# A change to a kernel

A Trainium2 kernel in raw Bass for eight cores. Each change is traced through the code before it is run; then its result is given, and at the end why.

## The inputs

From the reference program:

~~~python
kernel_name = 'mk_recurrent_d1_jaxref_1024_5a69b7'
def setup_inputs(seed: int = 0):
    np.random.seed(seed)
    _w = jnp.asarray
    def _L0_attn_setup():
        import jax, jax.numpy as jnp
        import numpy as np
        N_EMBD = 1024
        N_HEAD = 16
        HEAD_DIM = N_EMBD // N_HEAD
        LATENT_DIM = N_EMBD // 2
        B, T = (4, 2048)
        key = jax.random.key(seed)
        ks = jax.random.split(key, 5)
        def init(k, fan_in, fan_out):
            bound = 1.0 / np.sqrt(fan_in)
            return jax.random.uniform(k, (fan_in, fan_out), jnp.float32, -bound, bound)
        return {'x': jax.random.normal(ks[0], (B, T, N_EMBD), jnp.float32), 'Wc_down': init(ks[1], N_EMBD, LATENT_DIM), 'Wq_up': init(ks[2], LATENT_DIM, N_EMBD), 'Wkv_up': init(ks[3], LATENT_DIM, 2 * HEAD_DIM), 'Wc_proj': init(ks[4], N_EMBD, N_EMBD)}
    _L0_attn_in = _L0_attn_setup()
    def _L0_ffn_setup():
        import jax, jax.numpy as jnp
        import numpy as np
        DIM = 1024
        HIDDEN = 3072
        SCALE = 1.0 / 127.0
        def _dequant(w_int, dtype):
            return w_int.astype(dtype) * jnp.asarray(SCALE, dtype)
        key = jax.random.key(seed)
        k_x, k_g, k_u, k_d = jax.random.split(key, 4)
        x = jax.random.normal(k_x, (4, 2048, DIM), dtype=jnp.float32)
        w_gate = jax.random.randint(k_g, (HIDDEN, DIM), -127, 128, dtype=jnp.int32)
        w_up = jax.random.randint(k_u, (HIDDEN, DIM), -127, 128, dtype=jnp.int32)
        w_down = jax.random.randint(k_d, (DIM, HIDDEN), -127, 128, dtype=jnp.int32)
        return {'x': x, 'w_gate': w_gate, 'w_up': w_up, 'w_down': w_down}
    _L0_ffn_in = _L0_ffn_setup()
    _d = {
        "L0_attn_x": _L0_attn_in["x"],
        "L0_attn_Wc_down": _L0_attn_in["Wc_down"],
        "L0_attn_Wq_up": _L0_attn_in["Wq_up"],
        "L0_attn_Wkv_up": _L0_attn_in["Wkv_up"],
        "L0_attn_Wc_proj": _L0_attn_in["Wc_proj"],
        "L0_ffn_w_gate": _L0_ffn_in["w_gate"],
        "L0_ffn_w_up": _L0_ffn_in["w_up"],
        "L0_ffn_w_down": _L0_ffn_in["w_down"],
    }
    _x0 = _d["L0_attn_x"]
    _d["L0_attn_x"] = jax.random.normal(jax.random.fold_in(jax.random.key(seed), 1), (2, 8192, 1024), dtype=_x0.dtype)
    del _x0
    return _d
~~~

## The kernel

This version passes the check below. Parts that the changes do not touch are left out, as marked.

~~~python
from collections import deque
from contextlib import ExitStack
import numpy as np
import ml_dtypes
import concourse.bass as bass
import concourse.mybir as mybir
from concourse.bass_utils import run_bass_kernel_spmd
F32 = mybir.dt.float32
BF16 = mybir.dt.bfloat16
I32 = mybir.dt.int32
AF = mybir.ActivationFunctionType
ALU = mybir.AluOpType
AX = mybir.AxisListType
MAGIC = 0x5F3759DF
SIG = 1.0 / 127.0
EPS = 1e-5
T = 8192
D = 1024
NH = 16
HD = 64
LAT = 512
FH = 3072
NG = T // 512
DK = D // 128
LK = LAT // 128
FM = FH // 128
OWN = NG * 128
NP = NH // 2
VW = 66
NBLK = NG // 4
XR = 4
WR = 3
DR = 11
PR = 6
NPASS = 4
LB = NG - 4
PRO = 4
SCALE3 = 0.25 * SIG ** 3
INF = 1e18
class Tok:
    __slots__ = ("sem", "val", "t")
    def __init__(self, sem, val, t):
        self.sem = sem
        self.val = val
        self.t = t
class Prog:
    RATE = {"sync": 250.0, "gpsimd": 170.0}
    LAT = {"tensor": 150.0, "vector": 110.0, "scalar": 200.0, "gpsimd": 150.0}
    def __init__(self, nc, es):
        self.nc = nc
        self.es = es
        self.items = {}
        self.sems = {}
        self.only_pe = {}
        self.T = {"tensor": 0.0, "vector": 0.0, "scalar": 0.0, "gpsimd": 0.0, "sync": 0.0}
        self.dma_t = {"sync": 0.0, "gpsimd": 0.0}
    def sem(self, name):
        if name not in self.sems:
            self.sems[name] = [self.es.enter_context(self.nc.semaphore(name)), 0, 0.0]
        return self.sems[name]
    def op(self, engine, emit, waits=(), inc=None, cost=0.0, dma=0):
        tok = None
        handle = None
        by = 0
        ws = [t for t in waits if t is not None]
        t = self.T[engine]
        for w in ws:
            t = max(t, w.t)
        t += cost
        self.T[engine] = t
        if dma:
            self.dma_t[engine] = max(self.dma_t[engine], t) + dma / self.RATE[engine]
            t = self.dma_t[engine] + 4500.0
        else:
            t += self.LAT.get(engine, 0.0)
        if inc is not None:
            ent = self.sem(inc)
            by = 16 if dma else 1
            ent[1] += by
            ent[2] = t
            handle = ent[0]
            tok = Tok(handle, ent[1], t)
            self.only_pe[id(handle)] = self.only_pe.get(id(handle), True) and engine == "tensor"
        self.items.setdefault(engine, []).append((emit, ws, handle, by))
        return tok
    def total(self, name):
        ent = self.sem(name)
        return Tok(ent[0], ent[1], ent[2])
    def emit(self, block):
        def body_of(name, ops):
            def body(eng):
                seen = {}
                for emit, ws, handle, by in ops:
                    need = {}
                    for t in ws:
                        k = id(t.sem)
                        if k not in need or need[k][1] < t.val:
                            need[k] = (t.sem, t.val)
                    for k, (sem, val) in need.items():
                        if seen.get(k, 0) >= val:
                            continue
                        seen[k] = val
                        if name == "tensor" and self.only_pe.get(k):
                            continue
                        eng.wait_ge(sem, val)
                    ins = emit(eng)
                    if handle is not None:
                        ins.then_inc(handle, by)
            return body
        for name, ops in self.items.items():
            getattr(block, name)(body_of(name, ops))
def build_program():
    nc = bass.Bass("TRN2", target_bir_lowering=False, dynamic_dma_scratch_size=8192)
    xb_d = nc.dram_tensor("xb", [T, D], F32, kind="ExternalInput")
    xo_d = nc.dram_tensor("xo", [OWN, D], F32, kind="ExternalInput")
    wc_d = nc.dram_tensor("wc", [D, LAT], F32, kind="ExternalInput")
    wq_d = nc.dram_tensor("wq", [LAT, D], F32, kind="ExternalInput")
    wkv_d = nc.dram_tensor("wkv", [LAT, 2 * HD], F32, kind="ExternalInput")
    wproj_d = nc.dram_tensor("wproj", [D, D], F32, kind="ExternalInput")
    wgu_d = nc.dram_tensor("wgu", [FM, 128, 2 * D], I32, kind="ExternalInput")
    wd_d = nc.dram_tensor("wd", [24, 128, 1024], I32, kind="ExternalInput")
    ident_d = nc.dram_tensor("ident", [128, 128], BF16, kind="ExternalInput")
    halves_d = nc.dram_tensor("halves", [128, 256], BF16, kind="ExternalInput")
    mask_d = nc.dram_tensor("mask", [128, 256], BF16, kind="ExternalInput")
    out_d = nc.dram_tensor("out", [OWN, D], F32, kind="ExternalOutput")
    wgub_d = nc.dram_tensor("wgub", [FM, 128, 2 * D], BF16, kind="Internal")
    wdb_d = nc.dram_tensor("wdb", [24, 128, 1024], BF16, kind="Internal")
    own_d = nc.dram_tensor("ownx", [NG, 128, D], BF16, kind="Internal")
    s_d = nc.dram_tensor("s_spill", [NG, 128, D], BF16, kind="Internal")
    es = ExitStack()
    def sbuf(n, s, d):
        return es.enter_context(nc.sbuf_tensor(n, s, d))
    wc_sb = sbuf("wc_sb", [128, DK, LAT], BF16)
    wq_sb = sbuf("wq_sb", [128, LK, D], BF16)
# ... lines 135 to 141 left out
    kT = sbuf("kT", [128, T], BF16)
    vaug = sbuf("vaug", [128, T // 128, VW], BF16)
# ... lines 144 to 148 left out
    latT = sbuf("latT", [128, LK, 128], BF16)
    sq_sb = sbuf("sq_sb", [128, D], BF16)
    ksq_sb = sbuf("ksq_sb", [128, 512], BF16)
    qT = sbuf("qT", [128, 2, NP, 128], BF16)
# ... lines 153 to 183 left out
    ps = es.enter_context(nc.psum_tensor("ps", [128, 4096], F32))
    AVB = 6
    def bank(b):
        return ps[:, b * 512:(b + 1) * 512]
    def bank16(b):
        return bank(b).bitcast(BF16)
    with es:
        p = Prog(nc, es)
        def MM(out, lhsT, rhs, start, stop, waits=(), tok=False, shared=False, cost=None):
            if cost is None:
                cost = max(29.0, rhs_cols(rhs) / 2.4 + 2)
            return p.op("tensor", lambda e: e.matmul(out, lhsT, rhs, start=start, stop=stop,
                                                     skip_group_check=shared),
                        waits, "pe" if tok else None, cost)
        def rhs_cols(ap):
            n = 1
            for d in ap.shape[1:]:
                n *= d
            return n
        def TP(out, in_, waits=(), tok=False):
            return p.op("tensor", lambda e: e.transpose(out, in_, ident_sb[:, :]),
                        waits, "pe" if tok else None, 56.0)
        def V(cost, emit, waits=()):
            return p.op("vector", emit, waits, "v", cost)
        def A(cost, emit, waits=()):
            return p.op("scalar", emit, waits, "a", cost)
        def P(cost, emit, waits=()):
            return p.op("gpsimd", emit, waits, "g", cost)
        def DMA(dst, src, sem, kb, waits=(), engine="sync"):
            return p.op(engine, lambda e: e.dma_start(dst, src), waits, sem,
                        60.0 if engine == "sync" else 1000.0, kb * 1024)
        def now():
            return p.T["tensor"]
        def ready(*toks):
            t = 0.0
            for k in toks:
                if k is None:
                    return INF
                t = max(t, k.t)
            return t
        h_free = []
        wd_free = [None] * DR
        x_tok = {}
        x_free = {}
        def x_place(j):
            if j < 4:
                return j
            return j if j < 11 else (j - 11) % XR
        def x_tile(j):
            q = x_place(j)
            if q < 4:
                return xt[:, q, :]
            return wdr_x[:, (q - 4) * D:(q - 3) * D] if q < 8 else h_x[:, (q - 8) * D:(q - 7) * D]
        def load_x(j):
            q = x_place(j)
            x_tok[j] = DMA(x_tile(j), xb_d[j * 128:(j + 1) * 128, :], f"x{q}", 512, [x_free.get(q)])
        load_x(0)
        load_x(1)
        t_id = DMA(ident_sb[:, :], ident_d[:, :], "c_id", 32)
        t_wc = DMA(wc_sb[:, :, :], wc_d.ap().rearrange("(k p) l -> p k l", p=128), "w_c", 2048, engine="gpsimd")
        t_wkv = DMA(wkv_v, wkv_d.ap().rearrange("(k p) n -> p k n", p=128), "w_kv", 256, engine="gpsimd")
        load_x(2)
        load_x(3)
        t_hv = DMA(halves_sb[:, :], halves_d[:, :], "c_hv", 64)
        t_mk = DMA(mask_sb[:, :], mask_d[:, :], "c_mk", 64)
        t_wq = DMA(wq_sb[:, :, :], wq_d.ap().rearrange("(k p) m -> p k m", p=128), "w_q", 2048, engine="gpsimd")
        for j in range(4, 11):
            load_x(j)
        P(200, lambda e: e.memset(ones_sb[:, :], 1.0))
        P(300, lambda e: e.memset(vaug[:, :, HD:VW], 1.0))
        P(1500, lambda e: e.memset(p_dg[:, :, :], 0.0))
        t_cst = P(100, lambda e: e.memset(kmx[:, 0:1], 0.0))
        A(1300, lambda e: e.preload_act_table(AF.Exp))
        free_banks = {4: [], 5: [], 7: []}
        def bank_t():
            if not free_banks:
                return INF
            return min(ready(*f) for f in free_banks.values())
        def take():
            b = min(free_banks, key=lambda k: ready(*free_banks[k]))
            return b, free_banks.pop(b)
        def give(b, toks):
            free_banks[b] = toks
        teff_tok = []
        def gen_teff():
            cp = []
            for q in range(4):
                yield lambda: max(ready(t_wc, t_id), bank_t())
                b, fr = take()
                dst = bank16(b)
                for i in range(8):
                    k, lc = 2 * q + i // 4, i % 4
                    mm = TP(dst[:, i * 128:(i + 1) * 128], wc_sb[:, k, lc * 128:(lc + 1) * 128],
                            [t_wc, t_id] + fr if i == 0 else [], tok=(i == 7))
                src4 = dst.rearrange("p (k l c) -> p l k c", k=2, l=4)
                dst4 = wct_v[:, :, 2 * q * 128:(2 * q + 2) * 128].rearrange("p l (k c) -> p l k c", k=2)
                if q % 2:
                    ev = V(690, lambda e, dst4=dst4, src4=src4: e.tensor_copy(dst4, src4), [mm])
                else:
                    ev = A(930, lambda e, dst4=dst4, src4=src4: e.activation(dst4, src4, AF.Copy), [mm])
                give(b, [ev])
                cp.append(ev)
            for hf in range(2):
                yield lambda: max(ready(t_wkv, *cp), bank_t())
                b, fr = take()
                for m4 in range(4):
                    m = 4 * hf + m4
                    for k in range(LK):
                        mm = MM(bank(b)[:, m4 * 128:(m4 + 1) * 128], wct_v[:, k, m * 128:(m + 1) * 128],
                                wkv_v[:, k, :], k == 0, k == LK - 1,
                                cp + [t_wkv] + fr if m4 == 0 and k == 0 else [], tok=(m4 == 3 and k == LK - 1))
                tf_v = bank(b).rearrange("p (k n) -> p k n", k=4)
                ms = slice(4 * hf, 4 * hf + 4)
                for out, col in ((teffk[:, ms, 0:64], 0), (teffk[:, ms, 64:128], 0), (teffv[:, ms, :], 64)):
                    src = tf_v[:, :, col:col + 64]
                    if hf == 0:
                        ev = A(400, lambda e, out=out, src=src: e.activation(out, src, AF.Copy), [mm])
                    else:
                        ev = V(430, lambda e, out=out, src=src: e.tensor_copy(out, src), [mm])
                give(b, [ev])
                teff_tok.append(ev)
            h_free.append(mm)
        xn_tok = {}
        xn_free = [None] * 4
        nrm_tok = {}
        nw_free = [None, None]
        tp_done = set()
        def ln_tiles(j0, n):
            h = (j0 // 4) % 2
            agg = None
            for j in range(j0, j0 + n):
                xs = x_tile(j)
                s6 = st6[:, j % 8, :]
                yield lambda j=j: ready(x_tok.get(j))
                V(600, lambda e, xs=xs, s6=s6: e.bn_stats(s6[:, 0:6], xs[:, 0:512]),
                  [x_tok[j], nrm_tok.get(j - 8)])
                yield lambda: 0.0
                b2 = V(600, lambda e, xs=xs, s6=s6: e.bn_stats(s6[:, 6:12], xs[:, 512:1024]))
                agg = V(250, lambda e, j=j, s6=s6: e.bn_aggr(mv[:, j % 8, :], s6), [b2])
            yield lambda: 0.0
            js = slice(j0 % 8, j0 % 8 + n)
            c0 = j0 % 4
            v = nw[:, h, 0 + c0:c0 + n]
            y = nw[:, h, 4 + c0:4 + c0 + n]
            t = nw[:, h, 8 + c0:8 + c0 + n]
            yi = y.bitcast(I32)
            a = P(230, lambda e: e.tensor_scalar(v, mv[:, js, 1], EPS, None, ALU.add), [agg])
            a = P(230, lambda e: e.tensor_scalar(yi, v.bitcast(I32), -0.5, float(MAGIC), ALU.mult, ALU.add), [a])
            for it in range(2):
                dst = y if it == 0 else rstd[:, js]
                a = P(230, lambda e: e.tensor_tensor(t, y, y, ALU.mult), [a])
                a = P(230, lambda e: e.tensor_tensor(t, t, v, ALU.mult), [a])
                a = P(230, lambda e: e.tensor_scalar(t, t, -0.5, 1.5, ALU.mult, ALU.add), [a])
                a = P(230, lambda e, dst=dst: e.tensor_tensor(dst, t, y, ALU.mult), [a])
            shared = j0 < 4 * PRO
            if shared:
                a = P(230, lambda e: e.tensor_tensor(t, mv[:, js, 0], rstd[:, js], ALU.mult), [a])
                a = P(230, lambda e: e.tensor_scalar(nmr[:, js], t, -1.0, None, ALU.mult), [a])
            for j in range(j0, j0 + n):
                xs = x_tile(j)
                yield lambda j=j, a=a: ready(a) if j < 4 or j - 4 in tp_done else INF
                if shared:
                    w = A(1150, lambda e, j=j, xs=xs: e.activation(
                        xn[:, j % 4, :], xs, AF.Identity, bias=nmr[:, j % 8:j % 8 + 1],
                        scale=rstd[:, j % 8:j % 8 + 1]), [a, xn_free[j % 4]])
                else:
                    w = V(830, lambda e, j=j, xs=xs: e.tensor_scalar(
                        xn[:, j % 4, :], xs, mv[:, j % 8, 0:1], rstd[:, j % 8:j % 8 + 1],
                        ALU.subtract, ALU.mult), [a, xn_free[j % 4]])
                q = x_place(j)
                xn_tok[j] = nrm_tok[j] = x_free[q] = w
                if 4 <= q < 8:
                    for i in range(DR):
                        wd_free[i] = w
                elif q >= 8:
                    h_free.append(w)
                else:
                    nxt = j + 11 if j < 4 else j + XR
                    if nxt < T // 128:
                        load_x(nxt)
        def ln_all():
            yield from ln_tiles(0, 2)
            yield from ln_tiles(2, 2)
            for g in range(1, NG):
                yield from ln_tiles(4 * g, 4)
        xnT_free = [[]]
        own_free = [[], []]
        own_spill = {}
# ... lines 372 to 374 left out
        xnT_tok = {}
        k_tok = {}
        v_tok = {}
        kmx_tok = {}
        q_tok = {}
        bias_tok = {}
        lat_free = [None]
        sq_free = [None]
        ksq_free = [None]
        qT_free = [None, None]
# ... lines 385 to 387 left out
        def gen_group(g):
            evs = []
            for jj in range(4):
                j = 4 * g + jj
                yield lambda: max(ready(xn_tok.get(j), t_id), bank_t())
                b, fr = take()
                dst = bank16(b)
                for c in range(DK):
                    mm = TP(dst[:, c * 128:(c + 1) * 128], xn[:, j % 4, c * 128:(c + 1) * 128],
                            [xn_tok[j], t_id] + fr if c == 0 else [], tok=(c == DK - 1))
                xn_free[j % 4] = mm
                tp_done.add(j)
                src8 = dst.rearrange("p (k n) -> p k n", k=DK)
                dst8 = xnT[:, :, jj * 128:(jj + 1) * 128]
                if g < PRO:
                    ev = A(930, lambda e, dst8=dst8, src8=src8: e.activation(dst8, src8, AF.Copy),
                           [mm] + xnT_free[0])
                else:
                    ev = V(680, lambda e, dst8=dst8, src8=src8: e.tensor_copy(dst8, src8),
                           [mm] + xnT_free[0])
                give(b, [ev])
                evs.append(ev)
            yield lambda: 0.0 if g < 4 or g - 2 in q_done else INF
            par = g % 2
            src = xnT[:, :, :].rearrange("p k (j r) -> p k j r", r=128)[:, :, :, 0:32]
            dst = own_f[:, g, :, :] if g < 4 else own_st[:, par, :, :]
            oc = P(1300, lambda e: e.tensor_copy(dst.rearrange("p k (j r) -> p k j r", r=32), src),
                   evs + (own_free[par] if g >= 4 else []))
            own_src[g] = dst
            own_tok[g] = oc
            if g >= 4:
                own_spill[g] = DMA(own_d[g, :, :], dst.rearrange("p k n -> p (k n)"), f"os{par}", 256, [oc])
            xnT_tok[g] = evs
            yield lambda: max(ready(*teff_tok, *evs) if len(teff_tok) == 2 else INF, bank_t())
            b, fr = take()
            for k in range(DK):
                mm = MM(bank(b), teffk[:, k, :], xnT[:, k, :], k == 0, k == DK - 1,
                        evs + teff_tok + fr if k == 0 else [], tok=(k == DK - 1))
            kev = V(690, lambda e, b=b: e.tensor_copy(kT[:, g * 512:(g + 1) * 512], bank(b)), [mm])
            give(b, [kev])
            k_tok[g] = kev
            ksq = P(1100, lambda e: e.tensor_tensor(ksq_sb[:, :], kT[:, g * 512:(g + 1) * 512],
                                                   kT[:, g * 512:(g + 1) * 512], ALU.mult), [kev, ksq_free[0]])
            yield lambda: bank_t()
            b, fr = take()
            for jj in range(4):
                for k in range(DK):
                    mm = MM(bank(b)[:, jj * 64:(jj + 1) * 64], xnT[:, k, jj * 128:(jj + 1) * 128],
                            teffv[:, k, :], k == 0, k == DK - 1,
                            fr if jj == 0 and k == 0 else [], tok=(jj == 3 and k == DK - 1))
            vev = V(430, lambda e, b=b: e.tensor_copy(
                vaug[:, 4 * g:4 * g + 4, 0:HD],
                bank(b)[:, 0:256].rearrange("p (j d) -> p j d", j=4)), [mm, t_cst])
            give(b, [vev])
            v_tok[g] = vev
            xnT_free[0] = [mm, oc]
            yield lambda: max(ready(ksq), bank_t())
            b, fr = take()
            mm = MM(bank(b), ones_sb[:, :], ksq_sb[:, :], True, True, [ksq, t_cst] + fr, tok=True)
            ksq_free[0] = mm
            r = V(690, lambda e, b=b: e.reduce_max(kmx[:, g + 1:g + 2], bank(b), axis=AX.X), [mm])
# ... lines 449 to 451 left out
        def gen_q(e):
# ... lines 453 to 457 left out
            for m in range(LK):
                for k in range(DK):
                    mm = MM(bank(b)[:, m * 128:(m + 1) * 128], wc_sb[:, k, m * 128:(m + 1) * 128],
                            own[:, k, :], k == 0, k == DK - 1,
                            [own_tok[e], t_wc] + fr if m == 0 and k == 0 else [],
                            tok=(m == LK - 1 and k == DK - 1))
                if m < LK - 1:
                    yield lambda: 0.0
            if e >= 4:
                own_free[par] = [own_spill[e], mm]
            q_done.add(e)
            lev = V(690, lambda en, b=b: en.tensor_copy(
                latT[:, :, :], bank(b).rearrange("p (k n) -> p k n", k=LK)), [mm, lat_free[0]])
            give(b, [lev])
            qe = None
            for half in range(2):
                yield lambda: max(ready(lev, t_wq), bank_t())
                b, fr = take()
                for m4 in range(4):
                    m = half * 4 + m4
                    for k in range(LK):
                        mm = MM(bank(b)[:, m4 * 128:(m4 + 1) * 128], wq_sb[:, k, m * 128:(m + 1) * 128],
                                latT[:, k, :], k == 0, k == LK - 1,
                                [lev, t_wq] + fr if m4 == 0 and k == 0 else [],
                                tok=(m4 == 3 and k == LK - 1))
                    if m4 == 1:
                        yield lambda: 0.0
                qe = V(690, lambda en, b=b, half=half: en.tensor_copy(
                    qT[:, par, half * 4:half * 4 + 4, :],
                    bank(b).rearrange("p (m n) -> p m n", m=4)), [mm, qT_free[par]])
                give(b, [qe])
            lat_free[0] = mm
            q_tok[e] = qe
            qf = qT[:, par, :, :].rearrange("p m n -> p (m n)")
            sq = P(2200, lambda en: en.tensor_tensor(sq_sb[:, :], qf, qf, ALU.mult), [qe, sq_free[0]])
            red = None
            for half in range(2):
                for o in range(2):
                    yield lambda: max(ready(sq, t_hv), bank_t())
                    b, fr = take()
                    mm = MM(bank(b), halves_sb[:, o * 128:(o + 1) * 128],
                            sq_sb[:, half * 512:(half + 1) * 512], True, True,
                            [sq, t_hv] + fr, tok=True)
                    red = V(690, lambda en, b=b, half=half, o=o: en.reduce_max(
                        bnd[:, par, half * 2 + o:half * 2 + o + 1], bank(b), axis=AX.X),
                        [mm, bnd_free[par]])
# ... lines 504 to 506 left out
            B = bnd[:, par, :]
# ... lines 508 to 531 left out
        gub_tok = {}
        def load_gu(n):
            if n < FM * NBLK:
                m, s = n % FM, n % WR
                dst = wgu[:, s, :, :, :].rearrange("p a k c -> p (a k c)")
                if n < FM:
                    gu_tok[n] = DMA(dst, wgu_d[m, :, :], f"fg{s}", 1024, [gu_free[s], gu_wb[s]], engine="gpsimd")
                else:
                    gu_tok[n] = DMA(dst, wgub_d[m, :, :], f"sg{s}", 512, [gu_free[s], gub_tok[m], gu_wb[s]])
                gu_wb[s] = None
        def keep_gu(n):
            if n < FM:
                s = n % WR
                gub_tok[n] = gu_wb[s] = DMA(wgub_d[n, :, :], wgu[:, s, :, :, :].rearrange("p a k c -> p (a k c)"),
                                            f"gub{s}", 512, [gu_tok[n]])
        def load_wd(n):
            if n < 24 * NBLK:
                c, s = n % 24, n % DR
                dst = wdr[:, s, :, :].rearrange("p a c -> p (a c)")
                if n < 24:
                    wd_tok[n] = DMA(dst, wd_d[c, :, :], f"fd{s}", 512, [wd_free[s], wd_wb[s]], engine="gpsimd")
                else:
                    wd_tok[n] = DMA(dst, wdb_d[c, :, :], f"sd{s}", 256, [wd_free[s], wdb_tok[c], wd_wb[s]])
                wd_wb[s] = None
        def keep_wd(n):
            if n < 24:
                s = n % DR
                wdb_tok[n] = wd_wb[s] = DMA(wdb_d[n, :, :], wdr[:, s, :, :].rearrange("p a c -> p (a c)"),
                                            f"wb{s}", 256, [wd_tok[n]])
# ... lines 561 to 577 left out
        def load_own(b):
            own_f_tok[b] = [DMA(own_f[:, tt, :, :].rearrange("p k n -> p (k n)"), own_d[4 * b + tt, :, :],
                                f"ow{tt}", 256, [own_spill[4 * b + tt], own_f_free[0]]) for tt in range(4)]
        def load_xo(e, nh, r):
            xo_tok[r] = DMA(xo_t[:, r, :], xo_d[e * 128:(e + 1) * 128, nh * 512:(nh + 1) * 512],
                            f"xo{r}", 256, [xo_free[r]])
        def own_ready(b):
            if b == 0:
                return ready(*[own_tok.get(g) for g in range(4)])
            if b not in own_f_tok:
                if all(4 * b + tt in own_spill for tt in range(4)):
                    load_own(b)
                else:
                    return INF
            return ready(*own_f_tok[b])
# ... lines 593 to 719 left out
        def four_t():
            ts = sorted(ready(*f) for f in free_banks.values())
            return ts[3] if len(ts) > 3 else INF
        def fetch(e, nh):
            q = e % 2
            if e < LB and (e, nh) in s_spill and (e, nh) not in fetched and not held[q]:
                held[q] = True
                fetched.add((e, nh))
                si_tok[q] = DMA(s_in[:, q, :], s_d[e, :, nh * 512:(nh + 1) * 512],
                                f"si{q}", 128, [s_spill[(e, nh)], si_free[q]])
                load_xo(e, nh, q)
        def end_ready(e, nh, tt, half):
            if half == 0 and acc_open[tt]:
                return INF
            if half == 1:
                fetch(e, nh)
                if e < LB and (e, nh) not in fetched or LB <= e < NG - 2 and (e, nh) not in s_spill:
                    return INF
            return 0.0
        def down_end(e, nh, tt, acc, bd=None):
# ... lines 740 to 763 left out
            t_free[0] = u1 = V(690, lambda en: en.scalar_tensor_tensor(
                dst, t_sb[:, :], 1.0, sm, ALU.add, ALU.mult),
                [t2, None if direct else own_f_free[0], acc_free[tt] if bd is not None else None])
            acc_free[tt] = u1
            if bd is not None:
                give(bd, [u1])
                ends.popleft()
            if direct:
                u2 = V(690, lambda en: en.scalar_tensor_tensor(av, part, SCALE3, av, ALU.mult, ALU.mult), [u1, t_part])
                over = nu == NU
                o = (V if over else P)(690 if over else 1200, lambda en: en.tensor_tensor(
                    av, av, res, ALU.add), [u2, t_res])
                if e < LB:
                    si_free[r] = u2
                    xo_free[r] = o
                    held[r] = False
                acc_free[tt] = DMA(out_d[e * 128:(e + 1) * 128, nh * 512:(nh + 1) * 512], av,
                                   f"ov{tt}" if over else f"out{tt}", 256, [o], engine="sync" if over else "gpsimd")
            else:
                kept[(e, nh)] = u1
            acc_open[tt] = False
            if tt < 2:
                fetch(e + 2, nh)
        units = []
        for e in range(NG):
            for hg in range(NPASS):
                order = [("full", t) for t in range(0, 4 * e, 2)] + [("dA", 4 * e), ("dB", 4 * e + 2)]
# ... lines 791 to 794 left out
        NU = len(units)
# ... lines 796 to 805 left out
        def p_view(u):
            ring, i = slot_of[u]
            return p_dg[:, i % 2, :] if ring == "d" else p_sb[:, i % PR, :]
        def p_prior(u):
            ring, i = slot_of[u]
            i -= 2 if ring == "d" else PR
            return (True, None) if i < 0 else ((ring, i) in ring_free, ring_free.get((ring, i)))
        def unit_t(u):
            e, hg, kind, t, first, last = units[u]
            if not p_prior(u)[0]:
                return INF
            return max(ready(k_tok.get(t // 4), q_tok.get(e)), ready(bias_tok.get(e)) - 1500.0)
        def emit_scores(us):
            jobs = []
            p.T["tensor"] += 94.0
            for u in us:
                e, hg, kind, t, first, last = units[u]
                par = e % 2
                lo = 64 if kind == "dB" else 0
                w = 128 - lo
                sb, fr = bufs.popleft()
                mm = None
                for tt in range(2):
                    for o in range(2):
                        r0 = 64 * o
                        c0 = (2 * sb + o) * 512 + tt * 2 * w
                        out = ps[:, c0:c0 + 2 * w].rearrange("p (m n) -> p m n", m=2)
                        mm = MM(out, kT[r0:r0 + 64, (t + tt) * 128:(t + tt + 1) * 128],
                                qT[r0:r0 + 64, par, 2 * hg:2 * hg + 2, lo:128], True, True,
                                fr + [k_tok[t // 4], q_tok[e]] if tt == 0 and o == 0 else [],
                                tok=(tt == 1 and o == 1), cost=w / 1.2 if o else 2.0)
                jobs.append((u, sb, mm))
            p.T["tensor"] += 104.0
            for u, sb, mm in jobs:
                e, hg, kind, t, first, last = units[u]
                par = e % 2
                bias = nbias[:, par, hg // 2:hg // 2 + 1]
                dst = p_view(u)
                src = ps[:, sb * 1024:(sb + 1) * 1024]
                cost = 996.0
                if kind == "dB":
                    src = src.rearrange("p (o n) -> p o n", o=2)[:, :, 0:256].rearrange("p o (a n) -> p o a n", n=64)
                    dst = dst.rearrange("p (o a n) -> p o a n", o=2, n=128)[:, :, :, 64:128]
                    cost = 632.0
                ex = A(cost, lambda en, dst=dst, src=src, bias=bias: en.activation(
                    dst, src, AF.Exp, bias=bias, scale=0.125),
                    [mm, p_prior(u)[1], bias_tok[e], t_cst if kind == "dB" else None])
                bufs.append((sb, [ex]))
                if kind != "full":
                    lo = 64 if kind == "dB" else 0
                    mk = p_view(u).rearrange("p (o a n) -> p o a n", o=2, n=128)[:, :, :, lo:lo + 64]
                    ex = V(430, lambda en, mk=mk: en.tensor_tensor(
                        mk, mk, mask_sb[:, :].rearrange("p (a n) -> p a n", n=64).unsqueeze(1)
                        .broadcast_to([128, 2, 4, 64]), ALU.mult), [ex, t_mk])
                p_tok[u] = ex
                if last and hg == NPASS - 1:
                    qT_free[par] = bufs[-1][1][0]
                    slot_done.add(e)
        def av_t(u):
            e, hg, kind, t, first, last = units[u]
            if last and e > 0 and (e - 1, hg // 2) not in epi_done:
                return INF
            return max(ready(p_tok.get(u), v_tok.get(t // 4)), ready(*av_free) if first and u else 0.0)
# ... lines 869 to 922 left out
        def gen_proj(e):
            par = e % 2
            mm = None
            for nh in range(2):
# ... lines 927 to 936 left out
                if (e, nh) in kept:
                    ks = keep[:, e - (NG - 2), nh * 512:(nh + 1) * 512]
                    u2 = V(690, lambda en, b=b, ks=ks: en.scalar_tensor_tensor(
                        ks, bank(b), SCALE3, ks, ALU.mult, ALU.mult), [mm, kept[(e, nh)]])
                    o = V(690, lambda en, ks=ks, nh=nh: en.tensor_tensor(
                        ks, ks, xo_last[:, e - LB, nh * 512:(nh + 1) * 512], ALU.add), [u2, xo_last_tok[e - LB]])
                    DMA(out_d[e * 128:(e + 1) * 128, nh * 512:(nh + 1) * 512], ks, f"out{nh}", 256, [o], engine="gpsimd")
                    give(b, [u2])
                elif e >= LB:
                    s_spill[(e, nh)] = V(690, lambda en, b=b, nh=nh: en.tensor_copy(
                        s_last[:, e - LB, nh * 512:(nh + 1) * 512], bank(b)), [mm, xn_free[e - LB]])
                    give(b, [s_spill[(e, nh)]])
                else:
                    sv = V(690, lambda en, b=b, nh=nh: en.tensor_copy(s_st[:, nh, :], bank(b)), [mm, s_free[nh]])
                    give(b, [sv])
                    s_free[nh] = s_spill[(e, nh)] = DMA(
                        s_d[e, :, nh * 512:(nh + 1) * 512], s_st[:, nh, :], f"sp{nh}", 128, [sv])
            yT_free[par] = mm
            proj_done.add(e)
        class Work:
            def __init__(self, gen):
                self.gen = gen
                self.done = False
                self.at = None
                self.step()
            def step(self):
                try:
                    self.at = next(self.gen)
                except StopIteration:
                    self.done = True
        def groups():
            for g in range(NG):
                yield from gen_group(g)
        def queries():
            for e in range(NG):
                yield from gen_q(e)
        def ffn():
            for b in range(NBLK):
                yield from gen_gu(b)
                for nh in range(2):
                    yield from (gen_down_alone(b, nh) if nu == NU else gen_down(b, nh))
        urgent = deque()
        background = deque()
# ... lines 980 to 982 left out
        nbuf = 2
        def later():
            yield lambda: ready(x_tok.get(8))
            load_gu(0)
            yield lambda: ready(x_tok.get(12))
            load_gu(1)
            load_gu(2)
            t_wp[0] = DMA(wproj_sb[:, :, :], wproj_d.ap().rearrange("(k p) n -> p k n", p=128), "w_p", 4096,
                          engine="gpsimd")
            yield lambda: ready(xn_tok.get(T // 128 - 1))
            for q in range(4):
                xo_last_tok[q] = DMA(xo_last[:, q, :], xo_d[(LB + q) * 128:(LB + q + 1) * 128, :], f"x{q}", 512,
                                     [x_free[q]])
        work = [Work(queries()), Work(gen_teff()), Work(groups())]
        lazy = Work(ffn())
# ... lines 998 to 1011 left out
        while True:
# ... lines 1013 to 1017 left out
            best = None
            def offer(at, what):
                nonlocal best
                if at < INF and (best is None or best[0] > t0) and (best is None or at < best[0]):
                    best = (max(at, t0) if at > t0 else t0, what)
# ... lines 1023 to 1075 left out
                na += 1
            else:
                what.step()
        p.op("sync", lambda en: en.nop(), [p.total(f"{o}{r}") for o in ("out", "ov") for r in range(4)])
        block = es.enter_context(nc.Block())
        p.emit(block)
    return nc
def own_class(i):
    return [i] + [c for c in range(4) if c != i]
def stage_core_inputs(c, x, shared):
    b, i = c // 4, c % 4
    cls = own_class(i)
    xb = x[b].reshape(NG, 4, 32, 4, D)[:, :, :, cls, :].transpose(0, 1, 3, 2, 4)
    xo = x[b].reshape(NG * 128, 4, D)[:, i, :]
    key = (4 * np.arange(32)[None, :] + np.asarray(cls)[:, None]).reshape(128, 1)
# ... lines 1091 to 1098 left out
    def chunks(w):
        return w.T.reshape(DK, 128, FM, 128).transpose(2, 1, 0, 3)
# ... lines 1101 to 1111 left out
def assemble(results):
    out = np.empty((2, NG * 128, 4, D), np.float32)
    for c in range(8):
        b, i = c // 4, c % 4
        out[b, :, i, :] = np.asarray(results[c]["out"])
    return out.reshape(2, T, D)
def kernel(L0_attn_x, L0_attn_Wc_down, L0_attn_Wq_up, L0_attn_Wkv_up,
           L0_attn_Wc_proj, L0_ffn_w_gate, L0_ffn_w_up, L0_ffn_w_down):
    f = lambda a, d: np.ascontiguousarray(np.asarray(a, d))
    x = f(L0_attn_x, np.float32)
    shared = stage_shared(
        f(L0_attn_Wc_down, np.float32), f(L0_attn_Wq_up, np.float32),
        f(L0_attn_Wkv_up, np.float32), f(L0_attn_Wc_proj, np.float32),
        f(L0_ffn_w_gate, np.int32), f(L0_ffn_w_up, np.int32), f(L0_ffn_w_down, np.int32))
    nc = build_program()
    in_maps = [stage_core_inputs(c, x, shared) for c in range(8)]
    res = run_bass_kernel_spmd(nc, in_maps, core_ids=list(range(8)))
    return assemble(res.results)
~~~

## The check

Each version is built for the chip and then run in the instruction-level simulator with its race detector on. The run must end, and the outputs must be finite and agree with the reference within bounds. A version can fail by a data race, a semaphore race, a deadlock, NaN or inf, wrong values, a read of memory that it has not written, or a refusal by the build. The simulator fills memory that was never written with NaN and refuses most reads of bytes that still belong to an earlier tile.

## Change 1, to the kernel above

~~~diff
--- before.py
+++ after.py
@@ -45,6 +45,7 @@
         self.t = t
 class Prog:
     RATE = {"sync": 250.0, "gpsimd": 170.0}
+    FIRST = {"sync": 200.0, "gpsimd": 140.0}
     LAT = {"tensor": 150.0, "vector": 110.0, "scalar": 200.0, "gpsimd": 150.0}
     def __init__(self, nc, es):
         self.nc = nc
@@ -69,8 +70,9 @@
         t += cost
         self.T[engine] = t
         if dma:
-            self.dma_t[engine] = max(self.dma_t[engine], t) + dma / self.RATE[engine]
-            t = self.dma_t[engine] + 4500.0
+            at = max(self.dma_t[engine], t)
+            self.dma_t[engine] = at + dma / (self.RATE if at > 35e3 else self.FIRST)[engine]
+            t = self.dma_t[engine] + (4500.0 if at > 35e3 else 2200.0)
         else:
             t += self.LAT.get(engine, 0.0)
         if inc is not None:
@@ -209,6 +211,18 @@
             return p.op("scalar", emit, waits, "a", cost)
         def P(cost, emit, waits=()):
             return p.op("gpsimd", emit, waits, "g", cost)
+        def on_scalar(ca, cv, waits):
+            w = ready(*[t for t in waits if t is not None])
+            return max(p.T["scalar"], w) + ca + p.LAT["scalar"] < max(p.T["vector"], w) + cv + p.LAT["vector"]
+        def sooner(cv, cg, emit, waits):
+            w = ready(*[t for t in waits if t is not None])
+            tv = max(p.T["vector"], w) + cv + p.LAT["vector"]
+            tg = max(p.T["gpsimd"], w) + cg + p.LAT["gpsimd"]
+            return V(cv, emit, waits) if tv < tg else P(cg, emit, waits)
+        def evict(first, dst, src, waits, ca=600, cv=690):
+            if first and on_scalar(ca, cv, waits):
+                return A(ca, lambda e: e.activation(dst, src, AF.Copy), waits)
+            return V(cv, lambda e: e.tensor_copy(dst, src), waits)
         def DMA(dst, src, sem, kb, waits=(), engine="sync"):
             return p.op(engine, lambda e: e.dma_start(dst, src), waits, sem,
                         60.0 if engine == "sync" else 1000.0, kb * 1024)
@@ -234,9 +248,9 @@
             if q < 4:
                 return xt[:, q, :]
             return wdr_x[:, (q - 4) * D:(q - 3) * D] if q < 8 else h_x[:, (q - 8) * D:(q - 7) * D]
-        def load_x(j):
+        def load_x(j, behind=None):
             q = x_place(j)
-            x_tok[j] = DMA(x_tile(j), xb_d[j * 128:(j + 1) * 128, :], f"x{q}", 512, [x_free.get(q)])
+            x_tok[j] = DMA(x_tile(j), xb_d[j * 128:(j + 1) * 128, :], f"x{q}", 512, [x_free.get(q), behind])
         load_x(0)
         load_x(1)
         t_id = DMA(ident_sb[:, :], ident_d[:, :], "c_id", 32)
@@ -246,9 +260,11 @@
         load_x(3)
         t_hv = DMA(halves_sb[:, :], halves_d[:, :], "c_hv", 64)
         t_mk = DMA(mask_sb[:, :], mask_d[:, :], "c_mk", 64)
-        t_wq = DMA(wq_sb[:, :, :], wq_d.ap().rearrange("(k p) m -> p k m", p=128), "w_q", 2048, engine="gpsimd")
+        wq_v = wq_d.ap().rearrange("(k p) m -> p k m", p=128)
+        t_wqs = [DMA(wq_sb[:, 2 * i:2 * i + 2, :], wq_v[:, 2 * i:2 * i + 2, :], f"w_q{i}", 1024, engine="gpsimd")
+                 for i in range(2)]
         for j in range(4, 11):
-            load_x(j)
+            load_x(j, t_wc)
         P(200, lambda e: e.memset(ones_sb[:, :], 1.0))
         P(300, lambda e: e.memset(vaug[:, :, HD:VW], 1.0))
         P(1500, lambda e: e.memset(p_dg[:, :, :], 0.0))
@@ -277,10 +293,7 @@
                             [t_wc, t_id] + fr if i == 0 else [], tok=(i == 7))
                 src4 = dst.rearrange("p (k l c) -> p l k c", k=2, l=4)
                 dst4 = wct_v[:, :, 2 * q * 128:(2 * q + 2) * 128].rearrange("p l (k c) -> p l k c", k=2)
-                if q % 2:
-                    ev = V(690, lambda e, dst4=dst4, src4=src4: e.tensor_copy(dst4, src4), [mm])
-                else:
-                    ev = A(930, lambda e, dst4=dst4, src4=src4: e.activation(dst4, src4, AF.Copy), [mm])
+                ev = evict(True, dst4, src4, [mm], 930)
                 give(b, [ev])
                 cp.append(ev)
             for hf in range(2):
@@ -294,12 +307,13 @@
                                 cp + [t_wkv] + fr if m4 == 0 and k == 0 else [], tok=(m4 == 3 and k == LK - 1))
                 tf_v = bank(b).rearrange("p (k n) -> p k n", k=4)
                 ms = slice(4 * hf, 4 * hf + 4)
+                on_a = on_scalar(1050, 1050, [mm])
                 for out, col in ((teffk[:, ms, 0:64], 0), (teffk[:, ms, 64:128], 0), (teffv[:, ms, :], 64)):
                     src = tf_v[:, :, col:col + 64]
-                    if hf == 0:
-                        ev = A(400, lambda e, out=out, src=src: e.activation(out, src, AF.Copy), [mm])
+                    if on_a:
+                        ev = A(350, lambda e, out=out, src=src: e.activation(out, src, AF.Copy), [mm])
                     else:
-                        ev = V(430, lambda e, out=out, src=src: e.tensor_copy(out, src), [mm])
+                        ev = V(350, lambda e, out=out, src=src: e.tensor_copy(out, src), [mm])
                 give(b, [ev])
                 teff_tok.append(ev)
             h_free.append(mm)
@@ -342,7 +356,7 @@
             for j in range(j0, j0 + n):
                 xs = x_tile(j)
                 yield lambda j=j, a=a: ready(a) if j < 4 or j - 4 in tp_done else INF
-                if shared:
+                if shared and on_scalar(1150, 830, [a, xn_free[j % 4]]):
                     w = A(1150, lambda e, j=j, xs=xs: e.activation(
                         xn[:, j % 4, :], xs, AF.Identity, bias=nmr[:, j % 8:j % 8 + 1],
                         scale=rstd[:, j % 8:j % 8 + 1]), [a, xn_free[j % 4]])
@@ -364,7 +378,9 @@
         def ln_all():
             yield from ln_tiles(0, 2)
             yield from ln_tiles(2, 2)
-            for g in range(1, NG):
+            for j in range(4, 4 * PRO, 2):
+                yield from ln_tiles(j, 2)
+            for g in range(PRO, NG):
                 yield from ln_tiles(4 * g, 4)
         xnT_free = [[]]
         own_free = [[], []]
@@ -399,19 +415,14 @@
                 tp_done.add(j)
                 src8 = dst.rearrange("p (k n) -> p k n", k=DK)
                 dst8 = xnT[:, :, jj * 128:(jj + 1) * 128]
-                if g < PRO:
-                    ev = A(930, lambda e, dst8=dst8, src8=src8: e.activation(dst8, src8, AF.Copy),
-                           [mm] + xnT_free[0])
-                else:
-                    ev = V(680, lambda e, dst8=dst8, src8=src8: e.tensor_copy(dst8, src8),
-                           [mm] + xnT_free[0])
+                ev = evict(g < PRO, dst8, src8, [mm] + xnT_free[0], 930)
                 give(b, [ev])
                 evs.append(ev)
             yield lambda: 0.0 if g < 4 or g - 2 in q_done else INF
             par = g % 2
             src = xnT[:, :, :].rearrange("p k (j r) -> p k j r", r=128)[:, :, :, 0:32]
             dst = own_f[:, g, :, :] if g < 4 else own_st[:, par, :, :]
-            oc = P(1300, lambda e: e.tensor_copy(dst.rearrange("p k (j r) -> p k j r", r=32), src),
+            oc = (sooner if g < PRO else lambda cv, *a: P(*a))(600, 1050, lambda e: e.tensor_copy(dst.rearrange("p k (j r) -> p k j r", r=32), src),
                    evs + (own_free[par] if g >= 4 else []))
             own_src[g] = dst
             own_tok[g] = oc
@@ -423,10 +434,10 @@
             for k in range(DK):
                 mm = MM(bank(b), teffk[:, k, :], xnT[:, k, :], k == 0, k == DK - 1,
                         evs + teff_tok + fr if k == 0 else [], tok=(k == DK - 1))
-            kev = V(690, lambda e, b=b: e.tensor_copy(kT[:, g * 512:(g + 1) * 512], bank(b)), [mm])
+            kev = evict(g < PRO, kT[:, g * 512:(g + 1) * 512], bank(b), [mm])
             give(b, [kev])
             k_tok[g] = kev
-            ksq = P(1100, lambda e: e.tensor_tensor(ksq_sb[:, :], kT[:, g * 512:(g + 1) * 512],
+            ksq = (sooner if g < PRO else lambda cv, *a: P(*a))(430, 1100, lambda e: e.tensor_tensor(ksq_sb[:, :], kT[:, g * 512:(g + 1) * 512],
                                                    kT[:, g * 512:(g + 1) * 512], ALU.mult), [kev, ksq_free[0]])
             yield lambda: bank_t()
             b, fr = take()
@@ -435,9 +446,8 @@
                     mm = MM(bank(b)[:, jj * 64:(jj + 1) * 64], xnT[:, k, jj * 128:(jj + 1) * 128],
                             teffv[:, k, :], k == 0, k == DK - 1,
                             fr if jj == 0 and k == 0 else [], tok=(jj == 3 and k == DK - 1))
-            vev = V(430, lambda e, b=b: e.tensor_copy(
-                vaug[:, 4 * g:4 * g + 4, 0:HD],
-                bank(b)[:, 0:256].rearrange("p (j d) -> p j d", j=4)), [mm, t_cst])
+            vev = evict(g < PRO, vaug[:, 4 * g:4 * g + 4, 0:HD],
+                        bank(b)[:, 0:256].rearrange("p (j d) -> p j d", j=4), [mm, t_cst], 400, 430)
             give(b, [vev])
             v_tok[g] = vev
             xnT_free[0] = [mm, oc]
@@ -466,30 +476,29 @@
             if e >= 4:
                 own_free[par] = [own_spill[e], mm]
             q_done.add(e)
-            lev = V(690, lambda en, b=b: en.tensor_copy(
-                latT[:, :, :], bank(b).rearrange("p (k n) -> p k n", k=LK)), [mm, lat_free[0]])
+            lev = evict(e < PRO, latT[:, :, :], bank(b).rearrange("p (k n) -> p k n", k=LK), [mm, lat_free[0]])
             give(b, [lev])
-            qe = None
+            qes = []
             for half in range(2):
-                yield lambda: max(ready(lev, t_wq), bank_t())
+                yield lambda: max(ready(lev, *t_wqs), bank_t())
                 b, fr = take()
                 for m4 in range(4):
                     m = half * 4 + m4
                     for k in range(LK):
                         mm = MM(bank(b)[:, m4 * 128:(m4 + 1) * 128], wq_sb[:, k, m * 128:(m + 1) * 128],
                                 latT[:, k, :], k == 0, k == LK - 1,
-                                [lev, t_wq] + fr if m4 == 0 and k == 0 else [],
+                                [lev] + t_wqs + fr if m4 == 0 and k == 0 else [],
                                 tok=(m4 == 3 and k == LK - 1))
                     if m4 == 1:
                         yield lambda: 0.0
-                qe = V(690, lambda en, b=b, half=half: en.tensor_copy(
-                    qT[:, par, half * 4:half * 4 + 4, :],
-                    bank(b).rearrange("p (m n) -> p m n", m=4)), [mm, qT_free[par]])
+                qe = evict(e < PRO, qT[:, par, half * 4:half * 4 + 4, :],
+                           bank(b).rearrange("p (m n) -> p m n", m=4), [mm, qT_free[par]])
                 give(b, [qe])
+                qes.append(qe)
             lat_free[0] = mm
-            q_tok[e] = qe
+            q_tok[e] = qes
             qf = qT[:, par, :, :].rearrange("p m n -> p (m n)")
-            sq = P(2200, lambda en: en.tensor_tensor(sq_sb[:, :], qf, qf, ALU.mult), [qe, sq_free[0]])
+            sq = (sooner if e < PRO else lambda cv, *a: P(*a))(750, 2000, lambda en: en.tensor_tensor(sq_sb[:, :], qf, qf, ALU.mult), qes + [sq_free[0]])
             red = None
             for half in range(2):
                 for o in range(2):
@@ -771,6 +780,7 @@
             if direct:
                 u2 = V(690, lambda en: en.scalar_tensor_tensor(av, part, SCALE3, av, ALU.mult, ALU.mult), [u1, t_part])
                 over = nu == NU
+                last = over and e >= LB and nh == 1
                 o = (V if over else P)(690 if over else 1200, lambda en: en.tensor_tensor(
                     av, av, res, ALU.add), [u2, t_res])
                 if e < LB:
@@ -778,7 +788,7 @@
                     xo_free[r] = o
                     held[r] = False
                 acc_free[tt] = DMA(out_d[e * 128:(e + 1) * 128, nh * 512:(nh + 1) * 512], av,
-                                   f"ov{tt}" if over else f"out{tt}", 256, [o], engine="sync" if over else "gpsimd")
+                                   f"ov{tt}" if last else f"out{tt}", 256, [o], engine="sync" if last else "gpsimd")
             else:
                 kept[(e, nh)] = u1
             acc_open[tt] = False
@@ -814,7 +824,7 @@
             e, hg, kind, t, first, last = units[u]
             if not p_prior(u)[0]:
                 return INF
-            return max(ready(k_tok.get(t // 4), q_tok.get(e)), ready(bias_tok.get(e)) - 1500.0)
+            return max(ready(k_tok.get(t // 4), *q_tok.get(e, [None])), ready(bias_tok.get(e)) - 1500.0)
         def emit_scores(us):
             jobs = []
             p.T["tensor"] += 94.0
@@ -832,7 +842,7 @@
                         out = ps[:, c0:c0 + 2 * w].rearrange("p (m n) -> p m n", m=2)
                         mm = MM(out, kT[r0:r0 + 64, (t + tt) * 128:(t + tt + 1) * 128],
                                 qT[r0:r0 + 64, par, 2 * hg:2 * hg + 2, lo:128], True, True,
-                                fr + [k_tok[t // 4], q_tok[e]] if tt == 0 and o == 0 else [],
+                                fr + [k_tok[t // 4]] + q_tok[e] if tt == 0 and o == 0 else [],
                                 tok=(tt == 1 and o == 1), cost=w / 1.2 if o else 2.0)
                 jobs.append((u, sb, mm))
             p.T["tensor"] += 104.0
@@ -854,7 +864,8 @@
                 if kind != "full":
                     lo = 64 if kind == "dB" else 0
                     mk = p_view(u).rearrange("p (o a n) -> p o a n", o=2, n=128)[:, :, :, lo:lo + 64]
-                    ex = V(430, lambda en, mk=mk: en.tensor_tensor(
+                    on_v = max(p.T["vector"], ex.t) <= max(p.T["gpsimd"], ex.t) + 700.0
+                    ex = (V if on_v else P)(430 if on_v else 1150, lambda en, mk=mk: en.tensor_tensor(
                         mk, mk, mask_sb[:, :].rearrange("p (a n) -> p a n", n=64).unsqueeze(1)
                         .broadcast_to([128, 2, 4, 64]), ALU.mult), [ex, t_mk])
                 p_tok[u] = ex
@@ -983,12 +994,11 @@
         nbuf = 2
         def later():
             yield lambda: ready(x_tok.get(8))
-            load_gu(0)
-            yield lambda: ready(x_tok.get(12))
-            load_gu(1)
-            load_gu(2)
             t_wp[0] = DMA(wproj_sb[:, :, :], wproj_d.ap().rearrange("(k p) n -> p k n", p=128), "w_p", 4096,
                           engine="gpsimd")
+            yield lambda: ready(x_tok.get(12))
+            for n in range(WR):
+                load_gu(n)
             yield lambda: ready(xn_tok.get(T // 128 - 1))
             for q in range(4):
                 xo_last_tok[q] = DMA(xo_last[:, q, :], xo_d[(LB + q) * 128:(LB + q + 1) * 128, :], f"x{q}", 512,
~~~

### Trace

1. The hunks, in order.
- `FIRST` and the `dma` timing in `op`: model times only; they change the issue order.
- New helpers `on_scalar`, `sooner` (vector or gpsimd), `evict` (scalar or vector).
- `load_x(j, behind)`: tiles 4 to 10 wait on `t_wc`.
- `wq_sb` loaded in two DMAs, semaphores `w_q0`, `w_q1`.
- `gen_teff`: evacuations choose an engine.
- `ln_tiles`: for `j0 < 16` the normalise goes to scalar or vector; `ln_all` uses pairs up to tile 15.
- `gen_group`, `g < 4`: `xnT`, `kT`, `vaug` copies through `evict`; `oc`, `ksq` through `sooner`.
- `gen_q`, `e < 4`: `lev`, `qe` through `evict`, `q_tok[e]` a list, `sq` through `sooner`.
- `down_end`: `last` picks `ov{tt}` on sync or `out{tt}` on gpsimd.
- `unit_t`, `emit_scores`: list token; mask multiply on vector or gpsimd.
- `later`: `wproj` first, then three `load_gu`.

2. Legality. Every `evict` has a PSUM source and an SBUF destination, on scalar or vector. `sooner` and the mask multiply touch only SBUF (`xnT`, `own_f`, `kT`, `ksq_sb`, `qT`, `sq_sb`, `p_sb`, `p_dg`, `mask_sb`), so gpsimd never gets a PSUM operand. The lambda `lambda cv, *a: P(*a)` drops the first cost and passes `(cost, emit, waits)`, which matches `P`. `evict` binds `dst` and `src` as arguments, so no loop variable is captured late.

3. `wq_sb`. `LK = 4`; the slices 0:2 and 2:4 cover all four chunks, each a casting DMA on gpsimd with its own semaphore reaching 16. The first matmul of each half waits on `[lev] + t_wqs + fr`. No printed line still uses `t_wq`. `load_x(j, t_wc)` adds a wait on a DMA that itself waits on nothing, so no cycle forms.

4. `gen_teff`. `cp` holds all four tokens and the first matmul waits on all of `cp`. Can the three copies of one `hf` split across engines and collide in bank `b`? `on_a` is computed once before the loop, so all three share an engine and `ev` is the last one. `teff_tok` holds both halves, and `evs + teff_tok + fr` waits on both.

5. `gen_group` and `gen_q` with mixed engines. Each `xnT` copy waits on `[mm] + xnT_free[0]`, where `xnT_free[0] = [mm, oc]`. `oc` and the K matmul wait on all of `evs`. `ksq` waits on `kev` and `ksq_free[0]`; `vev` keeps `t_cst`. The two `qT` halves can now land on different engines; `qes` holds both, and `sq` and the score matmul wait on the whole list. Does the next write of `qT[:, par]` wait for `sq`? It waits on `qT_free[par]`, an exp behind `bias_tok[e]`; the bias lines are left out.

6. `ln_tiles` in pairs, the `nw` scratch. `j0 = 4`: `h = 1`, `c0 = 0`, columns 0:2, 4:6, 8:10. `j0 = 6`: `c0 = 2`, columns 2:4, 6:8, 10:12. These are disjoint, and all `nw` work stays in the gpsimd chain.

7. Reuse of `mv`, `rstd`, `nmr`, slot `j % 8`. The first `bn_stats` of tile `j` waits on `nrm_tok.get(j - 8)`, the normalise of tile `j - 8` on whichever engine it took. That normalise waited on the last `a` of its chain, which reads `mv[:, js]`. `bn_aggr` follows on vector through `b2`. The gpsimd rewrite of `rstd[:, js]` waits on `agg` of the last tile, after the `bn_stats` of every tile in the call. Both readers are covered.

8. The aliased x tiles. `x_place(j)` gives 4 to 7 in `wdr_x` and 8 to 10 in `h_x`. For 8 to 10, `h_free.append(w)` keeps every token. For 4 to 7 the code does `for i in range(DR): wd_free[i] = w`, overwriting. After tile 7 every `wd_free[i]` holds the token of tile 7 alone. Before the change tiles 4 to 7 were all normalised on scalar, so count `a >= value` of tile 7 came after those of tiles 4, 5, 6 on the same queue.

9. Now each tile asks `on_scalar(1150, 830, ...)`. Tiles 6 and 7 both wait on the same `a`. Take both engines idle: tile 6 gets vector, finishing at w + 940 against w + 1350. Tile 7 then compares w + 1350 with w + 830 + 940 = w + 1770 and gets scalar. With vector loaded, tile 6 gets scalar and tile 7 may get either. A split among tiles 4 to 7 is the likely result.

10. Does the split leave `load_wd` unordered? It writes `wdr[:, s]` after `[wd_free[s], wd_wb[s]]`, issued from gpsimd for `n < 24`. Say tile 6 is on vector and tile 7 on scalar. The direct wait covers scalar only. Tiles 4 and 5: gpsimd waited on `agg` of `j0 = 6`, a vector token issued after their normalises, so vector-side reads are covered, and scalar-side ones precede tile 7 on scalar. Tile 6 remains. Gpsimd waits on `agg` for `j0 = 8`, issued on vector after tile 6's normalise, and `oc` or a vector copy of group 1 also follows it. So the read is ordered if `load_wd(0)` sits on the gpsimd queue after such an instruction. In the mirror case (6 on scalar, 7 on vector) the order can come from a gpsimd wait that descends from the transposes of tile 6, which wait on `xn_tok[6]`: group 1's `evs`, then `oc`, `ksq` or a later `agg`. The callers of `load_wd` are left out, so its queue position is not visible. The FFN is `lazy` work, and `wd_free` is `None` until tile 4 is normalised, so the passing version already needs a gate there.

11. The mask multiply. It waits on `[ex, t_mk]`, and `p_tok[u]` takes its token. It reads and writes columns `lo:lo+64` of `p_view(u)`. The next exp into that slot waits on `p_prior(u)[1]`, set in the left-out `emit_av`. On gpsimd each partition reads only its own row, and `p_dg`'s memset precedes `t_cst`.

12. Output stores. With `over` true and `last` false, `o` runs on vector and the gpsimd DMA waits on `[o]`. `out{tt}` and `ov{tt}` each stay on one queue. Can two DMAs on `out{tt}` be in flight while a wait counts them? The Trainium skill, DMA: Bandwidth & Descriptors, warns that a later DMA's increments can fill the count of an earlier one. Within `down_end`, consecutive stores from `av` are chained through `acc_free[tt]`. `gen_proj` also stores on `out{nh}`, for `e` = 14, 15, without that chain. More `down_end` stores now use `out0`, `out1` in the `over` phase, and a wait on `acc_free[0]` could overlap such a store. `over` means all units are issued, so the last `gen_proj` falls near that point. The interleaving is set in left-out lines. The final wait takes `p.total` of all eight names; an unused one has value 0 and is skipped.

13. `later`. `load_gu(0..2)` use slots 0 to 2 as before; `wproj` only moves earlier on the gpsimd queue, and its readers go by `t_wp[0]`.

14. Weighing. No printed line gives a fault on every schedule. Two are possible: the single `wd_free` token of step 10 (a data race), and the shared `out0`/`out1` of step 12 (a semaphore race). The first comes earlier, but is likely closed by gpsimd's wait `[agg]` in the next `ln_tiles`. The riskiest access among those fully printed, the split `qT` write, is closed by `+ q_tok[e]` and `qes + [sq_free[0]]`. The forecast is a pass, with moderate confidence.

Verdict before the run: it passes the check (chance of passing: 57 in 100).

### Result

The version failed with a semaphore race.

~~~text
SemaphoreRace: DVE (I-6806) waits for semaphore $166 out0 >= 112, which can be met by Pool (I-1591) (incremented it to 112) and also by Pool (I-1597) (incremented it to 128): on hardware the wait may pass after either.
~~~

## Trying a fix

Step 12 found it. DVE's `out0 >= 112` is likely an `acc_free[0]` wait, and the increment to 128 likely `gen_proj`'s `out{nh}` store. `if last` now puts `over` stores there. Separate `gen_proj` stores, `out1` included, on a counted semaphore cure this and keep the gpsimd stores.

~~~diff
--- before.py
+++ after.py
@@ -952,5 +952,5 @@
                     o = V(690, lambda en, ks=ks, nh=nh: en.tensor_tensor(
                         ks, ks, xo_last[:, e - LB, nh * 512:(nh + 1) * 512], ALU.add), [u2, xo_last_tok[e - LB]])
-                    DMA(out_d[e * 128:(e + 1) * 128, nh * 512:(nh + 1) * 512], ks, f"out{nh}", 256, [o], engine="gpsimd")
+                    DMA(out_d[e * 128:(e + 1) * 128, nh * 512:(nh + 1) * 512], ks, "okeep", 256, [o], engine="gpsimd")
                     give(b, [u2])
                 elif e >= LB:
@@ -1087,5 +1087,5 @@
             else:
                 what.step()
-        p.op("sync", lambda en: en.nop(), [p.total(f"{o}{r}") for o in ("out", "ov") for r in range(4)])
+        p.op("sync", lambda en: en.nop(), [p.total(f"{o}{r}") for o in ("out", "ov") for r in range(4)] + [p.total("okeep")])
         block = es.enter_context(nc.Block())
         p.emit(block)
~~~

Only `down_end` then increments `out{tt}`, and its stores into one accumulator are chained through `acc_free[tt]`. The stores on `okeep` may overlap, but only the final wait reads that semaphore, and it asks for the full total. One semaphore is added and the issue order stays. What remains is a fault that this one hid, such as the single `wd_free` token of step 10, as the callers of `load_wd` sit in left-out lines. Chance of passing: 84 in 100.

The patched version passed the check.

The run bears out that `gen_proj`'s store was the other party, which the try called likely because the callers are left out. It does not test the `out1` half alone, and the patched version was not run on a chip. The patch cures the fault, adds no wait before the final one, and gives up only one more semaphore. The try's "chained through `acc_free[tt]`" rests partly on left-out lines: the wait is printed only for `bd is not None`.

## Why change 1 failed

The rule is in the Trainium skill, DMA: Bandwidth & Descriptors: when two DMAs in flight share a semaphore, the later one's increments can fill the earlier one's count. The `gen_proj` line also stands in the passing kernel. There `f"ov{tt}" if over` likely kept this `down_end` store off `out0`. A chip is exposed too: the wait can pass while the store still reads `av`.

The trace in hindsight. Step 12 named the place but left it at "The interleaving is set in left-out lines", and step 14 ranked it second and forecast a pass. The assumption was that an unseen schedule keeps the two stores apart. The issue order of the two stores on gpsimd cannot do that. The printed `gen_proj` DMA waits on `[o]`. That chain reaches an `acc_free` token through `kept[(e, nh)]`, the `u1` of `e` = 14 or 15, and that is accumulator 2 or 3 if `tt` is `e % 4`; it may reach others through the bank's `fr` or that `u1`'s own waits. So the printed waits order the store only if `o`, or an instruction that `o` waits for, comes after the wait on `out0` or after the increments that it counts. Counting the stores on `out0` (six for `e < LB` if `tt` is `e % 4`, which is left out, and a seventh at `(12, 0)`, likely still awaited before `nh` = 1 reuses `av`) would have put a live partial wait beside that unchained store.

The single `wd_free` token of step 10 remains in the patched version; the race detector reported nothing there in that schedule.

To carry over. When a change moves DMAs onto another semaphore name, list every DMA that increments that name and count the values. Each wait below the final total needs every later DMA on that semaphore ordered behind the wait, or behind the increments that the wait counted.
